# A change to a kernel

A Trainium2 kernel in Tile. Each change is traced through the code before it is run; then its result is given, and at the end why.

## The inputs

From the reference program:

~~~python
kernel_name = 'mk_recurrent_d1_jaxref_r8_0770d9'
_drawn_inputs = setup_inputs
def setup_inputs(seed: int=0):
    np.random.seed(seed)
    _w = jnp.asarray
    def _L0_attn_setup():
        import jax, jax.numpy as jnp
        import numpy as np
        K_FACTOR = 0.5
        key = jax.random.key(seed)
        k1, k2, k3, k4 = jax.random.split(key, 4)
        B, S, H, I = (1, 256, 512, 1376)
        x = jax.random.normal(k1, (B, S, H), dtype=jnp.float32)
        w_gate = jax.random.normal(k2, (I, H), dtype=jnp.float32) * 0.02
        w_up = jax.random.normal(k3, (I, H), dtype=jnp.float32) * 0.02
        w_down = jax.random.normal(k4, (H, I), dtype=jnp.float32) * 0.02
        return {'x': x, 'w_gate': w_gate, 'w_up': w_up, 'w_down': w_down}
    _L0_attn_in = _L0_attn_setup()
    def _L0_ffn_setup():
        import jax, jax.numpy as jnp
        import numpy as np
        DIM = 512
        INTER = 128
        E = 16
        GROUPS = 4
        LIM = 2
        K = 2
        SHARED_INTER = 2 * INTER
        SCALE = 1.0
        key = jax.random.key(seed)
        ks = jax.random.split(key, 16)
        def n(k, shape, s=0.02):
            return jax.random.normal(k, shape, jnp.float32) * s
        return {'x': jax.random.normal(ks[0], (1, 256, DIM), jnp.float32), 'router_w': n(ks[1], (DIM, E)), 'router_b': n(ks[2], (E,)), 'router_bias': n(ks[3], (E,), 1.0), 'ew1': n(ks[4], (E, DIM, INTER)), 'eb1': n(ks[5], (E, INTER)), 'ew2': n(ks[6], (E, DIM, INTER)), 'eb2': n(ks[7], (E, INTER)), 'ew3': n(ks[8], (E, INTER, DIM)), 'eb3': n(ks[9], (E, DIM)), 'sw1': n(ks[10], (DIM, SHARED_INTER)), 'sb1': n(ks[11], (SHARED_INTER,)), 'sw2': n(ks[12], (DIM, SHARED_INTER)), 'sb2': n(ks[13], (SHARED_INTER,)), 'sw3': n(ks[14], (SHARED_INTER, DIM)), 'sb3': n(ks[15], (DIM,))}
    _L0_ffn_in = _L0_ffn_setup()
    _d = {'L0_attn_x': _L0_attn_in['x'], 'L0_attn_w_gate': _L0_attn_in['w_gate'], 'L0_attn_w_up': _L0_attn_in['w_up'], 'L0_attn_w_down': _L0_attn_in['w_down'], 'L0_ffn_router_w': _L0_ffn_in['router_w'], 'L0_ffn_router_b': _L0_ffn_in['router_b'], 'L0_ffn_router_bias': _L0_ffn_in['router_bias'], 'L0_ffn_ew1': _L0_ffn_in['ew1'], 'L0_ffn_eb1': _L0_ffn_in['eb1'], 'L0_ffn_ew2': _L0_ffn_in['ew2'], 'L0_ffn_eb2': _L0_ffn_in['eb2'], 'L0_ffn_ew3': _L0_ffn_in['ew3'], 'L0_ffn_eb3': _L0_ffn_in['eb3'], 'L0_ffn_sw1': _L0_ffn_in['sw1'], 'L0_ffn_sb1': _L0_ffn_in['sb1'], 'L0_ffn_sw2': _L0_ffn_in['sw2'], 'L0_ffn_sb2': _L0_ffn_in['sb2'], 'L0_ffn_sw3': _L0_ffn_in['sw3'], 'L0_ffn_sb3': _L0_ffn_in['sb3']}
    _x0 = _d['L0_attn_x']
    _d['L0_attn_x'] = jax.random.normal(jax.random.fold_in(jax.random.key(seed), 1), (4, 256, 512), dtype=_x0.dtype)
    del _x0
    return _d
def setup_inputs(seed=0):
    import zlib
    import numpy as np
    out = dict(_drawn_inputs(seed))
    spreads = {}
    factors = {}
    for name, (base, spread) in spreads.items():
        noise = np.random.default_rng([zlib.crc32(name.encode()), seed]).standard_normal(out[name].shape)
        drawn = base * np.exp(spread * noise) if base else spread * noise
        out[name] = jnp.asarray(drawn.astype(out[name].dtype))
    for name, factor in factors.items():
        out[name] = (out[name] * factor).astype(out[name].dtype)
    return out
~~~

## The kernel

This version passes the check below.

~~~python
from contextlib import ExitStack
import concourse.bass as bass
import concourse.tile as tile
from concourse import mybir
from concourse.bass import ts
from concourse.masks import make_identity
from concourse._compat import with_exitstack
F32 = mybir.dt.float32
F16 = mybir.dt.float16
BF16 = mybir.dt.bfloat16
I32 = mybir.dt.int32
AF = mybir.ActivationFunctionType
ALU = mybir.AluOpType
AX = mybir.AxisListType
PSUM = bass.MemoryType.PSUM
DRAM = bass.MemoryType.DRAM
P = 128
H = 512
HC = H // P
I = 1376
IC = (I + P - 1) // P
K_DROP = I // 2
N_TOK = 1024
HALF = 512
TPH = HALF // P
E = 16
NG = 4
EPG = E // NG
NCH = E + 2
EPS = 1e-5
NEG = -3.0e38
COLS = [(0, 512), (512, 512), (1024, I - 1024)]
@with_exitstack
def swiglu_topk_gated_by_moe_kernel(
    ctx: ExitStack,
    tc: tile.TileContext,
    x: bass.AP,
    wg: bass.AP,
    wu: bass.AP,
    wd: bass.AP,
    wexp: bass.AP,
    bcols: bass.AP,
    b3: bass.AP,
    rw: bass.AP,
    rb: bass.AP,
    rbias: bass.AP,
    out: bass.AP,
):
    nc = tc.nc
    const = ctx.enter_context(tc.tile_pool(name="const", bufs=1))
    big = ctx.enter_context(tc.tile_pool(name="big", bufs=1))
    rows = ctx.enter_context(tc.tile_pool(name="rows", bufs=1))
    work = ctx.enter_context(tc.tile_pool(name="work", bufs=2))
    small = ctx.enter_context(tc.tile_pool(name="small", bufs=2))
    route = ctx.enter_context(tc.tile_pool(name="route", bufs=1))
    dram = ctx.enter_context(tc.tile_pool(name="dram", bufs=2, space=DRAM))
    ps = ctx.enter_context(tc.tile_pool(name="ps", bufs=4, space=PSUM))
    ps_y = ctx.enter_context(tc.tile_pool(name="ps_y", bufs=4, space=PSUM))
    def psum(name):
        return ps.tile([P, 512], F32, tag="mm", name=name)
    NT = N_TOK // P
    x_sb = big.tile([P, NT, H], F32, tag="x", name="x_sb")
    for t in range(NT):
        nc.sync.dma_start(x_sb[:, t, :], x[ts(t, P), :])
    wg_sb = big.tile([P, HC, I], F32, tag="wg", name="wg_sb")
    for c in range(HC):
        nc.sync.dma_start(wg_sb[:, c, :], wg[ts(c, P), :])
    rw_sb = const.tile([P, HC, E], F32, tag="rw", name="rw_sb")
    nc.gpsimd.dma_start(rw_sb, rw)
    rb_sb = const.tile([P, E], F32, tag="rb", name="rb_sb")
    nc.gpsimd.dma_start(rb_sb, rb.partition_broadcast(P))
    rbias_sb = const.tile([P, E], F32, tag="rbias", name="rbias_sb")
    nc.gpsimd.dma_start(rbias_sb, rbias.partition_broadcast(P))
    bcols_sb = const.tile([P, 2 * NCH], F32, tag="bcols", name="bcols_sb")
    nc.gpsimd.dma_start(bcols_sb, bcols)
    b3_sb = const.tile([E + 1, H], F32, tag="b3", name="b3_sb")
    nc.gpsimd.dma_start(b3_sb, b3)
    wu_sb = big.tile([P, HC, I], F32, tag="wu", name="wu_sb")
    wd_sb = big.tile([P, IC, H], F32, tag="wd", name="wd_sb")
    def load_down_weights():
        for c in range(HC):
            nc.gpsimd.dma_start(wu_sb[:, c, :], wu[ts(c, P), :])
        full = I // P
        nc.gpsimd.dma_start(
            wd_sb[:, :full, :], wd[: full * P, :].rearrange("(c p) h -> p c h", p=P)
        )
        nc.gpsimd.dma_start(wd_sb[: I - full * P, full, :], wd[full * P :, :])
    ident = const.tile([P, P], F32, tag="ident", name="ident")
    make_identity(nc, ident)
    eps_sb = const.tile([P, 1], F32, tag="eps", name="eps_sb")
    nc.vector.memset(eps_sb, EPS)
    order = const.tile([P, E], F32, tag="order", name="order")
    nc.gpsimd.iota(
        order, [[-1, E]], base=E, channel_multiplier=0, allow_small_or_imprecise_dtypes=True
    )
    ones = const.tile([P, I], BF16, tag="ones", name="ones")
    nc.gpsimd.memset(ones, 1.0)
    xnT = big.tile([P, HC, N_TOK], F32, tag="xnT", name="xnT")
    mv = const.tile([P, NT, 2], F32, tag="mv", name="mv")
    rstd = const.tile([P, NT], F32, tag="rstd", name="rstd")
    def layernorm(half):
        t0 = half * TPH
        for t in range(t0, t0 + TPH):
            st = small.tile([P, 6], F32, tag="st", name=f"st{t}")
            nc.vector.bn_stats(st, x_sb[:, t, :])
            nc.vector.bn_aggr(mv[:, t, :], st)
        r = rstd[:, t0 : t0 + TPH]
        var = mv[:, t0 : t0 + TPH, 1]
        ve = small.tile([P, TPH], F32, tag="ve", name=f"ve{half}")
        nc.vector.tensor_single_scalar(ve, var, EPS, ALU.add)
        sd = small.tile([P, TPH], F32, tag="sd", name=f"sd{half}")
        nc.scalar.activation(sd, var, AF.Sqrt, bias=eps_sb)
        r0 = small.tile([P, TPH], F32, tag="r0", name=f"r0_{half}")
        nc.vector.reciprocal(r0, sd)
        q = small.tile([P, TPH], F32, tag="q", name=f"q{half}")
        nc.vector.tensor_mul(q, r0, r0)
        nc.vector.tensor_mul(q, q, ve)
        nc.vector.tensor_scalar(q, q, -0.5, 1.5, ALU.mult, ALU.add)
        nc.vector.tensor_mul(r, r0, q)
        for t in range(t0, t0 + TPH):
            xn = work.tile([P, H], F32, tag="h", name=f"xn{t}", bufs=3)
            nc.vector.tensor_scalar(
                xn, x_sb[:, t, :], mv[:, t, 0:1], rstd[:, t : t + 1], ALU.subtract, ALU.mult
            )
            pt = psum(f"pt{t}")
            for c in range(HC):
                nc.tensor.transpose(pt[:, ts(c, P)], xn[:, ts(c, P)], ident)
            nc.scalar.copy(xnT[:, :, ts(t, P)], pt.rearrange("p (c n) -> p c n", c=HC))
    def bc(ap, n):
        return ap.unsqueeze(2).to_broadcast([P, TPH, n])
    def top2(v, n, tag):
        w = order[:, E - n :].unsqueeze(1).to_broadcast([P, TPH, n])
        marks = []
        for step in range(2):
            m = route.tile([P, TPH], F32, tag="tm", name=f"tm{tag}{step}")
            nc.vector.tensor_reduce(m, v, AX.X, ALU.max)
            pr = route.tile([P, TPH, n], F32, tag=f"pr{n}", name=f"pr{tag}{step}")
            nc.vector.tensor_tensor(pr, v, bc(m, n), ALU.is_equal)
            nc.vector.tensor_tensor(pr, pr, w, ALU.mult)
            f = route.tile([P, TPH], F32, tag="tf", name=f"tf{tag}{step}")
            nc.vector.tensor_reduce(f, pr, AX.X, ALU.max)
            oh = route.tile([P, TPH, n], F32, tag=f"oh{n}_{step}", name=f"oh{tag}{step}")
            nc.vector.tensor_tensor(oh, pr, bc(f, n), ALU.is_equal)
            marks.append(oh)
            if step == 0:
                v2 = route.tile([P, TPH, n], F32, tag=f"v2{n}", name=f"v2{tag}")
                nc.vector.scalar_tensor_tensor(v2, oh, NEG, v, ALU.mult, ALU.add)
                v = v2
        both = route.tile([P, TPH, n], F32, tag=f"both{n}", name=f"both{tag}")
        nc.vector.tensor_add(both, marks[0], marks[1])
        return both
    def router(half):
        t0 = half * TPH
        pl = psum(f"pl{half}")
        lv = pl[:, : TPH * E].rearrange("p (t e) -> p t e", t=TPH)
        for j in range(TPH):
            for c in range(HC):
                nc.tensor.matmul(
                    lv[:, j, :],
                    xnT[:, c, ts(t0 + j, P)],
                    rw_sb[:, c, :],
                    start=(c == 0),
                    stop=(c == HC - 1),
                )
        lg = route.tile([P, TPH, E], F32, tag="lg", name=f"lg{half}")
        nc.vector.tensor_tensor(
            lg, lv, rb_sb.unsqueeze(1).to_broadcast([P, TPH, E]), ALU.add
        )
        mx = route.tile([P, TPH], F32, tag="mx", name=f"mx{half}")
        nc.vector.tensor_reduce(mx, lg, AX.X, ALU.max)
        nc.vector.tensor_tensor(lg, lg, bc(mx, E), ALU.subtract)
        sc = route.tile([P, TPH, E], F32, tag="sc", name=f"sc{half}")
        nc.scalar.activation(sc, lg, AF.Exp)
        sm = route.tile([P, TPH], F32, tag="sm", name=f"sm{half}")
        nc.vector.tensor_reduce(sm, sc, AX.X, ALU.add)
        nc.vector.reciprocal(sm, sm)
        nc.vector.tensor_tensor(sc, sc, bc(sm, E), ALU.mult)
        nc.vector.tensor_tensor(
            sc, sc, rbias_sb.unsqueeze(1).to_broadcast([P, TPH, E]), ALU.add
        )
        gm = route.tile([P, TPH, NG], F32, tag="gm", name=f"gm{half}")
        nc.vector.tensor_reduce(
            gm, sc.rearrange("p t (g e) -> p t g e", g=NG), AX.X, ALU.max
        )
        keep = top2(gm, NG, f"g{half}")
        nc.vector.tensor_scalar(keep, keep, -1.0, -NEG, ALU.add, ALU.mult)
        mk = route.tile([P, TPH, E], F32, tag="mk", name=f"mk{half}")
        nc.vector.tensor_tensor(
            mk.rearrange("p t (g e) -> p (t g) e", g=NG),
            sc.rearrange("p t (g e) -> p (t g) e", g=NG),
            keep.rearrange("p t g -> p (t g)").unsqueeze(2).to_broadcast([P, TPH * NG, EPG]),
            ALU.add,
        )
        gate = top2(mk, E, f"e{half}")
        nc.vector.tensor_mul(gate, gate, sc)
        pg = psum(f"pg{half}")
        for j in range(TPH):
            nc.tensor.transpose(pg[:E, ts(j, P)], gate[:, j, :], ident)
        gT = small.tile([E + 1, HALF], F32, tag="gT", name=f"gT{half}")
        nc.vector.memset(gT, 1.0)
        nc.vector.tensor_copy(gT[:E, :], pg[:E, :])
        gd = dram.tile([E, HALF], F32, tag="gd", name=f"gd{half}")
        nc.sync.dma_start(gd, gT[:E, :])
        return gT, gd
    def gate_proj(t):
        s = rows.tile([P, I], F32, tag="s", name=f"s{t}", bufs=5)
        a = rows.tile([P, I], F32, tag="a", name=f"a{t}", bufs=4)
        for lo, n in COLS:
            pz = psum(f"pz{t}_{lo}")
            for c in range(HC):
                nc.tensor.matmul(
                    pz[:, :n],
                    xnT[:, c, ts(t, P)],
                    wg_sb[:, c, lo : lo + n],
                    start=(c == 0),
                    stop=(c == HC - 1),
                )
            nc.scalar.activation(s[:, lo : lo + n], pz[:, :n], AF.Silu)
        nc.vector.tensor_single_scalar(
            a.bitcast(I32), s.bitcast(I32), 0x7FFFFFFF, ALU.bitwise_and
        )
        return s, a
    class Search:
        def __init__(self, tiles, on_act, name):
            self.tiles, self.on_act, self.name = tiles, on_act, name
            self.cand = small.tile([P, len(tiles)], I32, tag=f"cand{on_act}", name=f"cand{name}")
            nc.vector.memset(self.cand.bitcast(F32), 2.0)
            self.bit = 30
        def count(self, i, cnt, c):
            junk = work.tile([P, I], BF16, tag="junk_d", name=f"jd{self.name}_{i}", bufs=1)
            nc.vector.tensor_scalar(
                junk, self.tiles[i], c, None, ALU.is_lt, ALU.add, accum_out=cnt
            )
        def step(self):
            b = self.bit
            if b < 0:
                return
            self.bit -= 1
            n = len(self.tiles)
            cnt = small.tile([P, n], F32, tag=f"cnt{self.on_act}", name=f"cnt{self.name}_{b}")
            cf = self.cand.bitcast(F32)
            for i in range(n):
                if self.on_act:
                    junk = work.tile([P, I], BF16, tag="junk_a", name=f"ja{self.name}_{b}_{i}", bufs=1)
                    nc.scalar.activation(
                        junk,
                        self.tiles[i],
                        AF.Sign,
                        bias=cf[:, i : i + 1],
                        scale=-1.0,
                        accum_out=cnt[:, i : i + 1],
                    )
                else:
                    self.count(i, cnt[:, i : i + 1], cf[:, i : i + 1])
            most = float(2 * (K_DROP - 1) - I if self.on_act else K_DROP - 1)
            flip = small.tile([P, n], I32, tag=f"flip{self.on_act}", name=f"flip{self.name}_{b}")
            nc.vector.tensor_scalar(flip, cnt, most, float(2**b), ALU.is_gt, ALU.mult)
            if b:
                nc.vector.scalar_tensor_tensor(
                    self.cand, flip, 1 << (b - 1), self.cand, ALU.bitwise_or, ALU.bitwise_xor
                )
            else:
                nc.vector.tensor_tensor(self.cand, self.cand, flip, ALU.bitwise_xor)
        def finish(self):
            while self.bit >= 0:
                self.step()
            n = len(self.tiles)
            if self.on_act:
                one = small.tile([P, n], I32, tag="one", name=f"one{self.name}")
                nc.vector.memset(one, 1)
                nxt = small.tile([P, n], I32, tag="nxt", name=f"nxt{self.name}")
                nc.vector.tensor_tensor(nxt, self.cand, one, ALU.add)
                cnt = small.tile([P, n], F32, tag="cntx", name=f"cntx{self.name}")
                for i in range(n):
                    self.count(i, cnt[:, i : i + 1], nxt.bitcast(F32)[:, i : i + 1])
                up = small.tile([P, n], I32, tag="up", name=f"up{self.name}")
                nc.vector.tensor_single_scalar(up, cnt, float(K_DROP - 1), ALU.is_le)
                nc.vector.tensor_tensor(self.cand, self.cand, up, ALU.add)
            return self.cand.bitcast(F32)
    def drop_smallest(t, s, a, thr):
        junk = work.tile([P, I], BF16, tag="junk_d", name=f"jl{t}", bufs=1)
        below = small.tile([P, 1], F32, tag="below", name=f"below{t}")
        nc.vector.tensor_scalar(junk, a, thr, None, ALU.is_lt, ALU.add, accum_out=below)
        nc.vector.tensor_single_scalar(below, below, float(-K_DROP), ALU.add)
        eq = work.tile([P, I], F16, tag="eq", name=f"eq{t}", bufs=1)
        nc.vector.tensor_scalar(eq, a, thr, None, ALU.is_equal)
        run = work.tile([P, I], F16, tag="run", name=f"run{t}", bufs=1)
        nc.vector.tensor_tensor_scan(run, ones, eq, below, ALU.mult, ALU.add)
        nc.vector.scalar_tensor_tensor(eq, run, 0.0, eq, ALU.is_gt, ALU.mult)
        nc.vector.scalar_tensor_tensor(run, a, thr, eq, ALU.is_gt, ALU.max)
        nc.gpsimd.tensor_tensor(s, s, run, ALU.mult)
    def load_expert(half, e):
        w = work.tile([P, 3 * H], F32, tag="wexp", name=f"wexp{half}_{e}")
        nc.sync.dma_start(w, wexp[e])
        return w
    def moe(half, gT, gd, each):
        cols = slice(half * HALF, (half + 1) * HALF)
        y = []
        for j in range(TPH):
            py = ps_y.tile([P, H], F32, tag="y", name=f"py{half}_{j}")
            nc.tensor.matmul(py, gT[:, ts(j, P)], b3_sb, start=True, stop=False)
            y.append(py)
        def up(e):
            w = load_expert(half, e)
            gb = None
            if e < E:
                gb = work.tile([P, HALF], F32, tag="gb", name=f"gb{half}_{e}", bufs=3)
                nc.sync.dma_start(gb, gd[e].partition_broadcast(P))
            pa, pb = psum(f"pa{half}_{e}"), psum(f"pb{half}_{e}")
            for k, pk in enumerate((pa, pb)):
                for c in range(HC):
                    nc.tensor.matmul(
                        pk,
                        w[:, k * H + c * P : k * H + (c + 1) * P],
                        xnT[:, c, cols],
                        start=(c == 0),
                        stop=(c == HC - 1),
                    )
            h = work.tile([P, HALF], F32, tag="h", name=f"h{half}_{e}", bufs=3)
            nc.scalar.activation(h, pa, AF.Silu, bias=bcols_sb[:, e : e + 1])
            nc.vector.scalar_tensor_tensor(
                h, pb, bcols_sb[:, NCH + e : NCH + e + 1], h, ALU.add, ALU.mult
            )
            if gb is not None:
                nc.gpsimd.tensor_tensor(h, h, gb, ALU.mult)
            return w, h
        def down(e, w, h):
            for j in range(TPH):
                nc.tensor.matmul(
                    y[j], h[:, ts(j, P)], w[:, 2 * H :], start=False, stop=(e == NCH - 1)
                )
        prev = None
        for e in range(NCH):
            cur = up(e)
            each(e)
            if prev is not None:
                down(e - 1, *prev)
            prev = cur
        down(NCH - 1, *prev)
        g = []
        for j in range(TPH):
            gj = work.tile([P, H], F32, tag="g", name=f"g{half}_{j}", bufs=TPH)
            nc.scalar.activation(gj, y[j], AF.Silu)
            g.append(gj)
        return g
    def up_down(t, s, g):
        for lo, n in COLS:
            pu = psum(f"pu{t}_{lo}")
            for c in range(HC):
                nc.tensor.matmul(
                    pu[:, :n],
                    xnT[:, c, ts(t, P)],
                    wu_sb[:, c, lo : lo + n],
                    start=(c == 0),
                    stop=(c == HC - 1),
                )
            nc.vector.tensor_mul(s[:, lo : lo + n], s[:, lo : lo + n], pu[:, :n])
        sT = work.tile([P, IC, P], F32, tag="sT", name=f"sT{t}", bufs=1)
        for c0 in range(0, IC, 4):
            n = min(4, IC - c0)
            pt = psum(f"ps{t}_{c0}")
            for c in range(c0, c0 + n):
                w = min(P, I - c * P)
                nc.tensor.transpose(pt[:w, ts(c - c0, P)], s[:, c * P : c * P + w], ident)
            full = min(n, I // P - c0)
            nc.scalar.copy(
                sT[:, c0 : c0 + full, :],
                pt[:, : full * P].rearrange("p (c n) -> p c n", c=full),
            )
            if full < n:
                w = I - (c0 + full) * P
                nc.scalar.copy(sT[:w, c0 + full, :], pt[:w, ts(full, P)])
        po = psum(f"po{t}")
        for c in range(IC):
            w = min(P, I - c * P)
            nc.tensor.matmul(
                po, sT[:w, c, :], wd_sb[:w, c, :], start=(c == 0), stop=(c == IC - 1)
            )
        nc.vector.tensor_mul(g, po, g)
        nc.gpsimd.tensor_tensor(g, g, x_sb[:, t, :], ALU.add)
        nc.sync.dma_start(out[ts(t, P), :], g)
    for half in range(2):
        layernorm(half)
    load_down_weights()
    routed = [router(half) for half in range(2)]
    S, A = {}, {}
    def half_moe(half):
        t0 = half * TPH
        searches = [
            Search([A[t0], A[t0 + 1]], False, f"d{half}"),
            Search([A[t0 + 2], A[t0 + 3]], True, f"a{half}"),
        ]
        def each(e):
            if e < E:
                for _ in range(2):
                    for q in searches:
                        q.step()
            elif e == E:
                for i, q in enumerate(searches):
                    thr = q.finish()
                    for k in range(2):
                        t = t0 + 2 * i + k
                        drop_smallest(t, S[t], A[t], thr[:, k : k + 1])
        return moe(half, *routed[half], each)
    for t in range(TPH):
        S[t], A[t] = gate_proj(t)
    g0 = half_moe(0)
    for j in range(TPH):
        up_down(j, S[j], g0[j])
        S[TPH + j], A[TPH + j] = gate_proj(TPH + j)
    g1 = half_moe(1)
    for j in range(TPH):
        up_down(TPH + j, S[TPH + j], g1[j])
def _layout(inputs):
    import numpy as np
    a = {k: np.asarray(v) for k, v in inputs.items()}
    def experts(routed, shared):
        sh = shared.reshape(H, 2, P).transpose(1, 0, 2)
        w = np.concatenate([routed, sh], 0)
        return w.reshape(NCH, HC, P, P).transpose(0, 2, 1, 3).reshape(NCH, P, H)
    w3 = np.concatenate([a["L0_ffn_ew3"], a["L0_ffn_sw3"].reshape(2, P, H)], 0)
    wexp = np.concatenate(
        [
            experts(a["L0_ffn_ew1"], a["L0_ffn_sw1"]),
            experts(a["L0_ffn_ew2"], a["L0_ffn_sw2"]),
            w3,
        ],
        2,
    )
    bcols = np.concatenate(
        [
            a["L0_ffn_eb1"],
            a["L0_ffn_sb1"].reshape(2, P),
            a["L0_ffn_eb2"],
            a["L0_ffn_sb2"].reshape(2, P),
        ],
        0,
    ).T
    arrays = {
        "x": a["L0_attn_x"].reshape(N_TOK, H),
        "wg": a["L0_attn_w_gate"].T,
        "wu": a["L0_attn_w_up"].T,
        "wd": a["L0_attn_w_down"].T,
        "wexp": wexp,
        "bcols": bcols,
        "b3": np.concatenate([a["L0_ffn_eb3"], a["L0_ffn_sb3"][None]], 0),
        "rw": a["L0_ffn_router_w"].reshape(HC, P, E).transpose(1, 0, 2),
        "rb": a["L0_ffn_router_b"],
        "rbias": a["L0_ffn_router_bias"],
    }
    return {k: np.ascontiguousarray(v) for k, v in arrays.items()}
def kernel(**inputs):
    import concourse.bacc as _bacc
    import concourse.tile as _tile
    from concourse import mybir as _mybir
    from concourse.bass_utils import run_bass_kernel_spmd as _run
    nc = _bacc.Bacc("TRN2", target_bir_lowering=False, num_devices=1)
    arrays, args = {}, []
    for name, a in _layout(inputs).items():
        arrays[f"in_{name}_dram"] = a
        args.append(
            nc.dram_tensor(f"in_{name}_dram", a.shape, _mybir.dt.from_np(a.dtype), kind="ExternalInput").ap()
        )
    args.append(nc.dram_tensor("out_0_dram", (N_TOK, H), F32, kind="ExternalOutput").ap())
    with _tile.TileContext(nc) as tc:
        swiglu_topk_gated_by_moe_kernel(tc, *args)
    r = _run(nc, [arrays], core_ids=[0])
    return r.results[0]["out_0_dram"].reshape(inputs["L0_attn_x"].shape)
~~~

## The check

Each version is built for the chip and then run in the instruction-level simulator with its race detector on. The run must end, and the outputs must be finite and agree with the reference within bounds. A version can fail by a data race, a semaphore race, a deadlock, NaN or inf, wrong values, a read of memory that it has not written, or a refusal by the build. The simulator fills memory that was never written with NaN and refuses most reads of bytes that still belong to an earlier tile. Tile gives a tile its slot at its first write; tiles of one tag take their slots in the order in which the code first writes them, while other ready work may be reordered; a deadlock over slots is found when the kernel is built. The race detector takes semaphore waits and drains, with what follows from them, as order. Queue order serves between TensorE's matmuls and transposes, except in the row-tile case below; on another engine it does not order a compute instruction's write after an earlier compute instruction's read, whatever the distance. It also counts as data races, when nothing orders them, two engines on one PSUM bank and 32-partition quadrant, reads included; two matmuls from different row tiles of one tiling mode into one bank and quadrant; and two Pool instructions in which different Q7 cores both read or both write the same 16 partitions, the cores being counted from each operand's start partition. A wait on an engine's compute instruction covers its earlier compute instructions. Most reads of SBUF or PSUM bytes last written under another tensor's name are refused, padding included.

## Change 1, to the kernel above

~~~diff
--- before.py
+++ after.py
@@ -30,8 +30,16 @@
 EPS = 1e-5
 NEG = -3.0e38
 COLS = [(0, 512), (512, 512), (1024, I - 1024)]
+AIM = K_DROP + 3.5
+C0 = 0.78
+DENS = 0.6135
+NEAR = 3.6**2
+GAINS = (1.0, 1.0, 0.5, 0.5)
+ROW_BUFS = 6
+SLOTS = 2
+GW = I + E
 @with_exitstack
-def swiglu_topk_gated_by_moe_kernel(
+def general_path(
     ctx: ExitStack,
     tc: tile.TileContext,
     x: bass.AP,
@@ -411,6 +419,456 @@
     g1 = half_moe(1)
     for j in range(TPH):
         up_down(TPH + j, S[TPH + j], g1[j])
+@with_exitstack
+def quick_path(
+    ctx: ExitStack,
+    tc: tile.TileContext,
+    x: bass.AP,
+    wg: bass.AP,
+    wu: bass.AP,
+    wd: bass.AP,
+    wexp: bass.AP,
+    bcols: bass.AP,
+    b3: bass.AP,
+    rw: bass.AP,
+    rb: bass.AP,
+    rbias: bass.AP,
+    out: bass.AP,
+    flag: bass.AP,
+):
+    nc = tc.nc
+    NT = N_TOK // P
+    const = ctx.enter_context(tc.tile_pool(name="const", bufs=1))
+    big = ctx.enter_context(tc.tile_pool(name="big", bufs=1))
+    rows = ctx.enter_context(tc.tile_pool(name="rows", bufs=1))
+    work = ctx.enter_context(tc.tile_pool(name="work", bufs=2))
+    small = ctx.enter_context(tc.tile_pool(name="small", bufs=2))
+    route = ctx.enter_context(tc.tile_pool(name="route", bufs=1))
+    dram = ctx.enter_context(tc.tile_pool(name="dram", bufs=1, space=DRAM))
+    ps = ctx.enter_context(tc.tile_pool(name="ps", bufs=8, space=PSUM))
+    def psum(name):
+        return ps.tile([P, 512], F32, tag="mm", name=name)
+    def load_x(t, again=""):
+        xt = work.tile([P, H], F32, tag="x", name=f"x{again}{t}", bufs=3)
+        nc.sync.dma_start(xt, x[ts(t, P), :])
+        return xt
+    wg_sb = big.tile([P, IC * H], F32, tag="wgd", name="wg_sb")[:, : HC * GW].rearrange(
+        "p (c n) -> p c n", c=HC
+    )
+    wg_v = wg.rearrange("(c p) n -> p c n", p=P)
+    def load_wg(k):
+        lo, n = COLS[k]
+        nc.sync.dma_start(wg_sb[:, :, lo : lo + n], wg_v[:, :, lo : lo + n])
+    X = {0: load_x(0)}
+    load_wg(0)
+    for t in range(1, 4):
+        X[t] = load_x(t)
+    load_wg(1)
+    nc.sync.dma_start(wg_sb[:, :, I:], rw)
+    load_wg(2)
+    rb_sb = const.tile([P, E], F32, tag="rb", name="rb_sb")
+    nc.gpsimd.dma_start(rb_sb, rb.partition_broadcast(P))
+    rbias_sb = const.tile([P, E], F32, tag="rbias", name="rbias_sb")
+    nc.gpsimd.dma_start(rbias_sb, rbias.partition_broadcast(P))
+    bcols_sb = const.tile([P, 2 * NCH], F32, tag="bcols", name="bcols_sb")
+    nc.gpsimd.dma_start(bcols_sb, bcols)
+    b3_sb = const.tile([E + 1, H], F32, tag="b3", name="b3_sb")
+    nc.gpsimd.dma_start(b3_sb, b3)
+    ident = const.tile([P, P], F32, tag="ident", name="ident")
+    make_identity(nc, ident)
+    eps_sb = const.tile([P, 1], F32, tag="eps", name="eps_sb")
+    nc.vector.memset(eps_sb, EPS)
+    ones = const.tile([P, P], F32, tag="ones", name="ones")
+    nc.gpsimd.memset(ones, 1.0)
+    def iota(n, step, base, mult, name):
+        v = const.tile([P, n], F32, tag=name, name=name)
+        nc.gpsimd.iota(
+            v, [[step, n]], base=base, channel_multiplier=mult, allow_small_or_imprecise_dtypes=True
+        )
+        return v
+    order = iota(E, -1, E, 0, "order")
+    iota8 = iota(8, 1, K_DROP, 0, "iota8")
+    rowid = iota(3, 1, 3 * P * E, 3, "rowid")
+    expid = iota(1, 0, E, 0, "expid")
+    xnT = big.tile([P, HC, N_TOK], F32, tag="xnT", name="xnT")
+    mv = const.tile([P, NT, 2], F32, tag="mv", name="mv")
+    rstd = const.tile([P, NT], F32, tag="rstd", name="rstd")
+    def layernorm(t0, n):
+        for t in range(t0, t0 + n):
+            st = small.tile([P, 6], F32, tag="st", name=f"st{t}")
+            nc.vector.bn_stats(st, X[t])
+            nc.vector.bn_aggr(mv[:, t, :], st)
+        r = rstd[:, t0 : t0 + n]
+        var = mv[:, t0 : t0 + n, 1]
+        ve = small.tile([P, n], F32, tag="ve", name=f"ve{t0}")
+        nc.vector.tensor_single_scalar(ve, var, EPS, ALU.add)
+        sd = small.tile([P, n], F32, tag="sd", name=f"sd{t0}")
+        nc.scalar.activation(sd, var, AF.Sqrt, bias=eps_sb)
+        r0 = small.tile([P, n], F32, tag="r0", name=f"r0_{t0}")
+        nc.vector.reciprocal(r0, sd)
+        q = small.tile([P, n], F32, tag="q", name=f"q{t0}")
+        nc.vector.tensor_mul(q, r0, r0)
+        nc.vector.tensor_mul(q, q, ve)
+        nc.vector.tensor_scalar(q, q, -0.5, 1.5, ALU.mult, ALU.add)
+        nc.vector.tensor_mul(r, r0, q)
+        for t in range(t0, t0 + n):
+            xn = work.tile([P, H], F32, tag="xn", name=f"xn{t}")
+            nc.vector.tensor_scalar(
+                xn, X[t], mv[:, t, 0:1], rstd[:, t : t + 1], ALU.subtract, ALU.mult
+            )
+            pt = psum(f"pt{t}")
+            for c in range(HC):
+                nc.tensor.transpose(pt[:, ts(c, P)], xn[:, ts(c, P)], ident)
+            nc.scalar.copy(xnT[:, :, ts(t, P)], pt.rearrange("p (c n) -> p c n", c=HC))
+    lg = route.tile([P, NT, E], F32, tag="lg", name="lg")
+    asum = const.tile([P, NT], F32, tag="asum", name="asum")
+    S, A = {}, {}
+    def gate(t, k):
+        lo, n = COLS[k]
+        w = n + E if k == 2 else n
+        if k == 0:
+            S[t] = rows.tile([P, I], F32, tag=f"s{t}", name=f"s{t}")
+        pz = psum(f"pz{t}_{lo}")
+        for c in range(HC):
+            nc.tensor.matmul(
+                pz[:, :w],
+                xnT[:, c, ts(t, P)],
+                wg_sb[:, c, lo : lo + w],
+                start=(c == 0),
+                stop=(c == HC - 1),
+            )
+        nc.scalar.activation(S[t][:, lo : lo + n], pz[:, :n], AF.Silu)
+        if k == 2:
+            nc.vector.tensor_tensor(lg[:, t, :], pz[:, n : n + E], rb_sb, ALU.add)
+            A[t] = row(f"a{t}")[:, :I]
+            nc.scalar.activation(A[t], S[t], AF.Abs, accum_out=asum[:, t : t + 1])
+    def row(name):
+        return rows.tile([P, IC * P], F32, tag="row", name=name, bufs=ROW_BUFS)
+    bad = const.tile([P, NT + 1], F32, tag="bad", name="bad")
+    class Search:
+        def __init__(self, t0, n):
+            self.t0, self.n = t0, n
+            self.c = small.tile([P, n], F32, tag="c", name=f"c{t0}")
+            mean = asum[:, t0 : t0 + n]
+            nc.vector.tensor_single_scalar(self.c, mean, C0 / I, ALU.mult)
+            self.slope = small.tile([P, n], F32, tag="slope", name=f"slope{t0}")
+            nc.vector.tensor_single_scalar(self.slope, mean, -1.0 / (DENS * I * I), ALU.mult)
+        def step(self, k):
+            t0, n = self.t0, self.n
+            d = small.tile([P, n], F32, tag="d", name=f"d{t0}_{k}")
+            for i in range(n):
+                junk = work.tile([P, I], BF16, tag="junk_a", name=f"ja{t0}_{k}_{i}", bufs=1)
+                nc.scalar.activation(
+                    junk, A[t0 + i], AF.Sign, bias=self.c[:, i : i + 1], scale=-1.0,
+                    accum_out=d[:, i : i + 1],
+                )
+            nc.vector.tensor_scalar(d, d, 0.5, I / 2 - AIM, ALU.mult, ALU.add)
+            m = small.tile([P, n], F32, tag="m", name=f"m{t0}_{k}")
+            nc.vector.tensor_mul(m, d, d)
+            nc.vector.scalar_tensor_tensor(m, m, NEAR, self.slope, ALU.is_gt, ALU.mult)
+            nc.vector.scalar_tensor_tensor(d, d, GAINS[k], m, ALU.mult, ALU.mult)
+            nc.vector.tensor_add(self.c, self.c, d)
+        def last(self):
+            t0, n = self.t0, self.n
+            self.cnt = small.tile([P, n], F32, tag="cnt", name=f"cnt{t0}")
+            self.v = small.tile([P, n, 8], F32, tag="v", name=f"v{t0}")
+            for i in range(n):
+                w = row(f"w{t0 + i}")[:, :I]
+                nc.vector.tensor_scalar(
+                    w, A[t0 + i], self.c[:, i : i + 1], None, ALU.is_lt, ALU.add,
+                    accum_out=self.cnt[:, i : i + 1],
+                )
+                nc.vector.scalar_tensor_tensor(
+                    w, A[t0 + i], self.c[:, i : i + 1], A[t0 + i], ALU.is_lt, ALU.mult
+                )
+                nc.vector.max(self.v[:, i, :], w)
+        def thresholds(self):
+            t0, n = self.t0, self.n
+            def b8(ap):
+                return ap.unsqueeze(2).to_broadcast([P, n, 8])
+            hit = small.tile([P, n, 8], F32, tag="hit", name=f"hit{t0}")
+            nc.vector.tensor_tensor(
+                hit, iota8.unsqueeze(1).to_broadcast([P, n, 8]), b8(self.cnt), ALU.is_equal
+            )
+            nc.vector.tensor_mul(hit, hit, self.v)
+            self.thr = small.tile([P, n], F32, tag="thr", name=f"thr{t0}")
+            nc.vector.tensor_reduce(self.thr, hit, AX.X, ALU.add)
+            nc.vector.tensor_tensor(hit, self.v, b8(self.thr), ALU.is_gt)
+            over = small.tile([P, n], F32, tag="over", name=f"over{t0}")
+            nc.vector.tensor_reduce(over, hit, AX.X, ALU.add)
+            nc.vector.scalar_tensor_tensor(
+                over, over, float(K_DROP), self.cnt, ALU.add, ALU.is_equal
+            )
+            nc.vector.scalar_tensor_tensor(over, self.thr, 0.0, over, ALU.is_gt, ALU.mult)
+            nc.vector.tensor_scalar(bad[:, t0 : t0 + n], over, -1.0, 1.0, ALU.mult, ALU.add)
+        def mask(self, i):
+            t = self.t0 + i
+            nc.vector.scalar_tensor_tensor(
+                S[t], A[t], self.thr[:, i : i + 1], S[t], ALU.is_gt, ALU.mult
+            )
+    def expert_tiles(name):
+        w12 = work.tile([P, 2 * H], F32, tag="w12", name=f"w12{name}")
+        w3 = work.tile([P, H], F32, tag="w3", name=f"w3{name}", bufs=4)
+        return w12, w3
+    def bc(ap, n):
+        return ap.unsqueeze(2).to_broadcast([P, NT, n])
+    def top2(v, n, tag):
+        w = order[:, E - n :].unsqueeze(1).to_broadcast([P, NT, n])
+        marks = []
+        for step in range(2):
+            m = route.tile([P, NT], F32, tag="tm", name=f"tm{tag}{step}")
+            nc.vector.tensor_reduce(m, v, AX.X, ALU.max)
+            pr = route.tile([P, NT, n], F32, tag=f"pr{n}", name=f"pr{tag}{step}")
+            nc.vector.tensor_tensor(pr, v, bc(m, n), ALU.is_equal)
+            nc.vector.tensor_tensor(pr, pr, w, ALU.mult)
+            f = route.tile([P, NT], F32, tag="tf", name=f"tf{tag}{step}")
+            nc.vector.tensor_reduce(f, pr, AX.X, ALU.max)
+            oh = route.tile([P, NT, n], F32, tag=f"oh{n}_{step}", name=f"oh{tag}{step}")
+            nc.vector.tensor_tensor(oh, pr, bc(f, n), ALU.is_equal)
+            marks.append(oh)
+            if step == 0:
+                v2 = route.tile([P, NT, n], F32, tag=f"v2{n}", name=f"v2{tag}")
+                nc.vector.scalar_tensor_tensor(v2, oh, NEG, v, ALU.mult, ALU.add)
+                v = v2
+        both = route.tile([P, NT, n], F32, tag=f"both{n}", name=f"both{tag}")
+        nc.vector.tensor_add(both, marks[0], marks[1])
+        return both
+    def scores():
+        mx = route.tile([P, NT], F32, tag="mx", name="mx")
+        nc.vector.tensor_reduce(mx, lg, AX.X, ALU.max)
+        nc.vector.tensor_tensor(lg, lg, bc(mx, E), ALU.subtract)
+        sc = route.tile([P, NT, E], F32, tag="sc", name="sc")
+        nc.scalar.activation(sc, lg, AF.Exp)
+        sm = route.tile([P, NT], F32, tag="sm", name="sm")
+        nc.vector.tensor_reduce(sm, sc, AX.X, ALU.add)
+        nc.vector.reciprocal(sm, sm)
+        nc.vector.tensor_tensor(sc, sc, bc(sm, E), ALU.mult)
+        nc.vector.tensor_tensor(
+            sc, sc, rbias_sb.unsqueeze(1).to_broadcast([P, NT, E]), ALU.add
+        )
+        return sc
+    def router():
+        sc = scores()
+        gm = route.tile([P, NT, NG], F32, tag="gm", name="gm")
+        nc.vector.tensor_reduce(
+            gm, sc.rearrange("p t (g e) -> p t g e", g=NG), AX.X, ALU.max
+        )
+        keep = top2(gm, NG, "g")
+        nc.vector.tensor_scalar(keep, keep, -1.0, -NEG, ALU.add, ALU.mult)
+        mk = route.tile([P, NT, E], F32, tag="mk", name="mk")
+        nc.vector.tensor_tensor(
+            mk.rearrange("p t (g e) -> p (t g) e", g=NG),
+            sc.rearrange("p t (g e) -> p (t g) e", g=NG),
+            keep.rearrange("p t g -> p (t g)").unsqueeze(2).to_broadcast([P, NT * NG, EPG]),
+            ALU.add,
+        )
+        both = top2(mk, E, "e")
+        pc = psum("pc")
+        nc.tensor.matmul(
+            pc[:, : NT * E], ones, both.rearrange("p t e -> p (t e)"), start=True, stop=True
+        )
+        use = route.tile([P, E], F32, tag="use", name="use")
+        nc.vector.tensor_reduce(
+            use, pc[:, : NT * E].rearrange("p (t e) -> p e t", t=NT), AX.X, ALU.add
+        )
+        nc.vector.scalar_tensor_tensor(use, use, 0.0, order, ALU.is_gt, ALU.mult)
+        first = route.tile([P, 8], F32, tag="first", name="first")
+        nc.vector.max(first, use)
+        nc.vector.tensor_single_scalar(
+            bad[:, NT : NT + 1], first[:, SLOTS : SLOTS + 1], 0.0, ALU.is_gt
+        )
+        back = route.tile([P, SLOTS], F32, tag="back", name="back")
+        nc.vector.tensor_single_scalar(back, first[:, :SLOTS], -3.0 * P, ALU.mult)
+        wrow = route.tile([P, SLOTS, 3], I32, tag="wrow", name="wrow")
+        for j in range(SLOTS):
+            nc.vector.tensor_scalar(wrow[:, j, :], rowid, back[:, j : j + 1], None, ALU.add)
+        grow = route.tile([P, SLOTS], I32, tag="grow", name="grow")
+        nc.vector.tensor_scalar(
+            grow, first[:, :SLOTS], -1.0, expid[:, 0:1], ALU.mult, ALU.add
+        )
+        gates = both
+        nc.vector.tensor_mul(gates, both, sc)
+        gT = route.tile([E + 1, N_TOK], F32, tag="gT", name="gT")
+        nc.vector.memset(gT, 1.0)
+        for half in range(2):
+            pg = psum(f"pg{half}")
+            for j in range(4):
+                nc.tensor.transpose(pg[:E, ts(j, P)], gates[:, 4 * half + j, :], ident)
+            nc.vector.tensor_copy(gT[:E, ts(half, 512)], pg[:E, :])
+        gd = dram.tile([E, N_TOK], F32, tag="gd", name="gd")
+        nc.sync.dma_start(gd, gT[:E, :])
+        slots = []
+        for j in range(SLOTS):
+            w = expert_tiles(f"slot{j}")
+            for k, part in enumerate((w[0][:, :H], w[0][:, H:], w[1])):
+                nc.gpsimd.indirect_dma_start(
+                    out=part,
+                    out_offset=None,
+                    in_=wexp.rearrange("e p (k h) -> (e p k) h", k=3),
+                    in_offset=bass.IndirectOffsetOnAxis(ap=wrow[:, j, k : k + 1], axis=0),
+                )
+            gb = rows.tile([P, N_TOK], F32, tag=f"gb{j}", name=f"gb{j}")
+            nc.gpsimd.indirect_dma_start(
+                out=gb,
+                out_offset=None,
+                in_=gd,
+                in_offset=bass.IndirectOffsetOnAxis(ap=grow[:, j : j + 1], axis=0),
+            )
+            mark = route.tile([P, E], F32, tag="mark", name=f"mark{j}")
+            nc.vector.tensor_scalar(mark, use, first[:, j : j + 1], None, ALU.is_equal)
+            b = route.tile([P, 2], F32, tag=f"bs{j}", name=f"bs{j}")
+            for k in range(2):
+                tmp = route.tile([P, E], F32, tag="btmp", name=f"btmp{j}{k}")
+                nc.vector.scalar_tensor_tensor(
+                    tmp, bcols_sb[:, k * NCH : k * NCH + E], 1.0, mark, ALU.mult, ALU.mult,
+                    accum_out=b[:, k : k + 1],
+                )
+            slots.append((w, b[:, 0:1], b[:, 1:2], gb))
+        return gT, slots
+    def up(t):
+        for lo, n in COLS:
+            pu = psum(f"pu{t}_{lo}")
+            for c in range(HC):
+                nc.tensor.matmul(
+                    pu[:, :n],
+                    xnT[:, c, ts(t, P)],
+                    wu_sb[:, c, lo : lo + n],
+                    start=(c == 0),
+                    stop=(c == HC - 1),
+                )
+            nc.vector.tensor_mul(S[t][:, lo : lo + n], S[t][:, lo : lo + n], pu[:, :n])
+    def expert(name, w, b1, b2, gb):
+        h = rows.tile([P, N_TOK], F32, tag=f"h{name}", name=f"h{name}")
+        for half in range(2):
+            cols = ts(half, 512)
+            pa, pb = psum(f"pa{name}_{half}"), psum(f"pb{name}_{half}")
+            for k, pk in enumerate((pa, pb)):
+                for c in range(HC):
+                    nc.tensor.matmul(
+                        pk,
+                        w[0][:, k * H + c * P : k * H + (c + 1) * P],
+                        xnT[:, c, cols],
+                        start=(c == 0),
+                        stop=(c == HC - 1),
+                    )
+            nc.scalar.activation(h[:, cols], pa, AF.Silu, bias=b1)
+            nc.vector.scalar_tensor_tensor(h[:, cols], pb, b2, h[:, cols], ALU.add, ALU.mult)
+            if gb is not None:
+                nc.gpsimd.tensor_tensor(h[:, cols], h[:, cols], gb[:, cols], ALU.mult)
+        return w[1], h
+    def finish(t, gT, ex):
+        xt = load_x(t, "r")
+        py = psum(f"py{t}")
+        nc.tensor.matmul(py, gT[:, ts(t, P)], b3_sb, start=True, stop=False)
+        for i, (w, h) in enumerate(ex):
+            nc.tensor.matmul(
+                py, h[:, ts(t, P)], w, start=False, stop=(i == len(ex) - 1)
+            )
+        g = work.tile([P, H], F32, tag="xn", name=f"g{t}")
+        nc.scalar.activation(g, py, AF.Silu)
+        s = S[t]
+        sT = row(f"sT{t}").rearrange("p (c n) -> p c n", c=IC)
+        for c0 in range(0, IC, 4):
+            n = min(4, IC - c0)
+            pt = psum(f"ps{t}_{c0}")
+            for c in range(c0, c0 + n):
+                w = min(P, I - c * P)
+                nc.tensor.transpose(pt[:w, ts(c - c0, P)], s[:, c * P : c * P + w], ident)
+            full = min(n, I // P - c0)
+            nc.scalar.copy(
+                sT[:, c0 : c0 + full, :],
+                pt[:, : full * P].rearrange("p (c n) -> p c n", c=full),
+            )
+            if full < n:
+                w = I - (c0 + full) * P
+                nc.scalar.copy(sT[:w, c0 + full, :], pt[:w, ts(full, P)])
+        po = psum(f"po{t}")
+        for c in range(IC):
+            w = min(P, I - c * P)
+            nc.tensor.matmul(
+                po, sT[:w, c, :], wd_sb[:w, c, :], start=(c == 0), stop=(c == IC - 1)
+            )
+        nc.vector.tensor_mul(g, po, g)
+        nc.gpsimd.tensor_tensor(g, g, xt, ALU.add)
+        nc.sync.dma_start(out[ts(t, P), :], g)
+    layernorm(0, 2)
+    layernorm(2, 2)
+    for t in range(4, NT):
+        X[t] = load_x(t)
+    wu_sb = big.tile([P, HC, I], F32, tag="wu", name="wu_sb")
+    wu_v = wu.rearrange("(c p) n -> p c n", p=P)
+    for lo, n in COLS:
+        nc.sync.dma_start(wu_sb[:, :, lo : lo + n], wu_v[:, :, lo : lo + n])
+    shared = []
+    for e in range(E, NCH):
+        w = expert_tiles(f"shared{e}")
+        nc.sync.dma_start(w[0], wexp[e, :, : 2 * H])
+        nc.sync.dma_start(w[1], wexp[e, :, 2 * H :])
+        shared.append((w, bcols_sb[:, e : e + 1], bcols_sb[:, NCH + e : NCH + e + 1], None))
+    layernorm(4, 4)
+    for k in range(3):
+        for t in range(4):
+            gate(t, k)
+    qa = Search(0, 4)
+    for t in range(4, NT):
+        for k in range(3):
+            gate(t, k)
+        qa.step(t - 4)
+    wd_sb = big.tile([P, IC * H], F32, tag="wgd", name="wd_sb").rearrange(
+        "p (c n) -> p c n", c=IC
+    )
+    full = I // P
+    nc.sync.dma_start(
+        wd_sb[:, :full, :], wd[: full * P, :].rearrange("(c p) h -> p c h", p=P)
+    )
+    nc.sync.dma_start(wd_sb[: I - full * P, full, :], wd[full * P :, :])
+    gT, routed = router()
+    ex = [expert(f"s{i}", *e) for i, e in enumerate(shared)]
+    qb = Search(4, 4)
+    for t in range(NT):
+        up(t)
+        if t == 1:
+            qa.last()
+        if t == 2:
+            qa.thresholds()
+        if t >= 4:
+            qb.step(t - 4)
+            qa.mask(t - 4)
+    qb.last()
+    qb.thresholds()
+    ex += [expert(f"r{i}", *e) for i, e in enumerate(routed)]
+    for i in range(4):
+        qb.mask(i)
+    for t in range(NT):
+        finish(t, gT, ex)
+    worst = small.tile([P, 1], F32, tag="worst", name="worst")
+    nc.vector.tensor_reduce(worst, bad, AX.X, ALU.add)
+    pf = psum("pf")
+    nc.tensor.matmul(pf[:1, :1], worst, ones[:, 0:1], start=True, stop=True)
+    nc.vector.tensor_single_scalar(flag[:1, :], pf[:1, :1], 0.0, ALU.is_gt)
+def swiglu_topk_gated_by_moe_kernel(
+    tc: tile.TileContext,
+    x: bass.AP,
+    wg: bass.AP,
+    wu: bass.AP,
+    wd: bass.AP,
+    wexp: bass.AP,
+    bcols: bass.AP,
+    b3: bass.AP,
+    rw: bass.AP,
+    rb: bass.AP,
+    rbias: bass.AP,
+    out: bass.AP,
+):
+    nc = tc.nc
+    args = (x, wg, wu, wd, wexp, bcols, b3, rw, rb, rbias, out)
+    with ExitStack() as keep:
+        pool = keep.enter_context(tc.tile_pool(name="flag", bufs=1))
+        flag = pool.tile([P, 1], I32, tag="flag", name="flag")
+        quick_path(tc, *args, flag)
+        v = nc.values_load(flag[0:1, 0:1], min_val=0, max_val=1)
+        with tc.If(v > 0):
+            general_path(tc, *args)
 def _layout(inputs):
     import numpy as np
     a = {k: np.asarray(v) for k, v in inputs.items()}
~~~

### Trace

1. The hunks in order.
 - Constants: adds `AIM`, `C0`, `DENS`, `NEAR`, `GAINS`, `ROW_BUFS = 6`, `SLOTS = 2`, `GW = I + E`. The old kernel is renamed `general_path`.
 - `quick_path` opens pools const, big, rows, work, small, route, dram and ps (8 banks, tag "mm"). New tags include "wgd" (wg, later wd), "x" (bufs=3), "xn", "row" (bufs=6), "w12", "w3" (4), `s0..s7`, `gb0/1`, the `h` tags and `gd` in DRAM.
 - `layernorm(t0, n)`, `gate`, a Newton-like `Search`, `router` with indirect gathers of two experts, `up`, `expert`, `finish`, then the driver and a flag.
 - A new top function runs `quick_path`, loads the flag and puts `general_path` under `tc.If(v > 0)`.

2. SBUF of `quick_path`, bytes per partition. big: 11·512·4 = 22528, xnT 16384, wu 22016, giving 60928. rows: 8·5504 = 44032, row 6·5632 = 33792, gb 8192, h 16384, giving 102400. work: x 6144, xn 4096, junk_a 2752, w12 8192, w3 8192, giving 29376. With 32-byte padding, const is 3744, small 2·672 = 1344, route 9472, flag 32. The total is 207296. The Trainium skill leaves about 208 KiB = 212992, so this fits.
 `general_path`: big 99328, rows 49536, work 49408, const 6048, small 5120, route 2560, giving 212000. The new flag tile brings it to 212032, still below 212992, since the quick pools close with their own exit stack before it opens. PSUM is 8 banks in one function and 4 + 4 in the other.

3. Does `wg_sb` fit its tile? HC·GW = 4·1392 = 5568 elements of 5632. Columns 0..1375 come from `load_wg`, columns 1376..1391 from `rw`. For `k == 2`, `w` = 352 + 16 = 368 columns, all written, inside one bank. Closed.

4. Slots of tag "x": `work.tile([P, H], F32, tag="x", name=f"x{again}{t}", bufs=3)`. The first writes come in code order: x0, x1, x2, x3, x4, x5, x6, x7, then the reloads xr0.. in `finish`.
 - Trip x0..x2: three slots a, b, c are free.
 - x3 takes slot a after x0's last read. The readers of x0 are `bn_stats(st, X[0])` and the `tensor_scalar` that makes xn0, both in `layernorm(0, 2)`. That call reduces over `mv[:, 0:2, 1]`, so it needs only x0 and x1. Of the loads on the sync queue, x0's readers need none of those written after x3's, `load_wg(1)` and later ones. `ident` comes from Pool, not from that queue. x3 proceeds.
 - x4 takes x1's slot, freed in the same call. `layernorm(2, 2)` needs x2 and x3, both resident. x5 takes x2's slot and x6 takes x3's slot.

5. The last load of that series: x7. Slots are then held by x4, x5 and x6, so x7 must take a slot released by one of these three. Who reads x4 last? The driver calls `layernorm(4, 4)`. Its first loop runs t = 4, 5, 6, 7: `nc.vector.bn_stats(st, X[t])` and `bn_aggr(mv[:, t, :], st)`. Then `var = mv[:, t0 : t0 + n, 1]` is mv of tiles 4..7, read whole by `tensor_single_scalar(ve, var, ...)` and by `nc.scalar.activation(sd, var, AF.Sqrt, ...)`. `r0`, `q` and `r = rstd[:, 4:8]` follow as single instructions on width 4. Only afterwards does the second loop read X[4] in `tensor_scalar(xn, X[t], mv[:, t, 0:1], rstd[:, t : t + 1], ...)`.

6. Can x4 be released before x7 is written? Its xn read depends on `rstd`, written by `tensor_mul(r, r0, q)`; that depends on `sd` and `ve`; those read mv[:, 7, 1], written by `bn_aggr` for t = 7; that depends on `bn_stats` of X[7], which reads the bytes of x7's load. x7's load waits for release of x4, x5 or x6.
 The xn reads of x5 and x6 depend on the same `rstd` instruction. So all three holders wait on x7, and x7 waits on a holder. Could reordering break the cycle? Each edge is a data dependency or a slot release, so no order of ready work helps. Could another tile hand over a slot? Tag "x" has only these three, and x0..x3 have already yielded theirs to x3, x4, x5 and x6: seven tiles have used three slots, leaving exactly x4, x5 and x6 live. The cycle is closed and occurs on every schedule.

7. Does the earlier pair hide the same fault? `layernorm(0, 2)` and `layernorm(2, 2)` hold two live tiles at a time, so three slots suffice. Only the width-4 call needs four.

8. Other slot tags, briefly. "row" has six: a0..a7 come first. a6 needs the release of one of a0..a5, but `qa.mask` and `qa.last` are written later, and their `w` rows come after a7 in the order of first writes. a0 is last read in `qa.mask(0)`, at t = 4 of the `up` loop, whereas a6 is written by `gate(6, 2)` earlier in code order. `mask` needs `thr`, hence `qa.last()`, whose `w0` row is first written after a6 and a7. With six slots held by a0..a5, a6 waits for one of them; a0..a3 wait for `thresholds`, which needs `w0`, queued behind a6. a4 and a5 are read by `qb`, whose `c` needs `asum` of a7. This is a second cycle of the same kind, counting a0..a7 as eight live rows against six.

9. Refusals that would come earlier at construction: the new vector operands have at most one PSUM input (`lg` from `pz`, `use` from `pc`), and Pool operands `h`, `gb`, `g` and `xt` are in SBUF. `max` writes eight values. The indirect gathers are issued from Pool, which the Trainium skill names for indirect DMA. The `wexp` gather rows are 512 wide: `wexp` viewed as (e p k) rows, index 3·P·e + 3·p + k, matching `rowid` minus 384·first. Nothing illegal is visible.

10. Weighing: both slot cycles are independent of data and of schedule, and are met while the kernel is scheduled, before any value or race can be observed. Space is sufficient, so no refusal for size precedes them. The forecast is a deadlock over slots, first at the fourth live tile of tag "x" in `layernorm(4, 4)`.

Verdict before the run: it deadlocks (chance of passing: 3 in 100).

### Result

The version deadlocked.

~~~text
DeadlockException: Deadlock detected!
Tile x7_198 (needed by I-199, InstDMACopy from kernel.py::453) is waiting for a slot of tag 'x' of pool 'work' (bufs=3); all of that tag's slots are held by x4_192, x5_194, x6_196.
Tile wd_sb_507 (needed by I-508, InstDMACopy from kernel.py::821) is waiting for a slot of tag 'wgd' of pool 'big' (bufs=1); all of that tag's slots are held by wg_sb_82.
If the tiles on a line above must be live at the same time, raise bufs= for their tag or give some of them another tag.
  line 923, in kernel: with _tile.TileContext(nc) as tc:
~~~

## Trying a fix

Steps 5 and 6 found it: x7_198 waits while x4_192, x5_194 and x6_196 hold tag 'x' (bufs=3). Likely wd_sb_507 waits on wg_sb_82 only downstream, because the gates need xnT. Step 8's second cycle, tag "row", is mended too, by masking a0..a3 before a5.

~~~diff
--- before.py
+++ after.py
@@ -806,5 +806,6 @@
         nc.sync.dma_start(w[1], wexp[e, :, 2 * H :])
         shared.append((w, bcols_sb[:, e : e + 1], bcols_sb[:, NCH + e : NCH + e + 1], None))
-    layernorm(4, 4)
+    layernorm(4, 2)
+    layernorm(6, 2)
     for k in range(3):
         for t in range(4):
@@ -814,5 +815,11 @@
         for k in range(3):
             gate(t, k)
-        qa.step(t - 4)
+        if t == 4:
+            for k in range(4):
+                qa.step(k)
+            qa.last()
+            qa.thresholds()
+            for i in range(4):
+                qa.mask(i)
     wd_sb = big.tile([P, IC * H], F32, tag="wgd", name="wd_sb").rearrange(
         "p (c n) -> p c n", c=IC
@@ -828,11 +835,6 @@
     for t in range(NT):
         up(t)
-        if t == 1:
-            qa.last()
-        if t == 2:
-            qa.thresholds()
         if t >= 4:
             qb.step(t - 4)
-            qa.mask(t - 4)
     qb.last()
     qb.thresholds()
~~~

Width-2 calls let x4 go before x7 is written. In "row", a0..a4 and one w row fill six slots; the masks then free four before a5, and later a4..a7 plus w rows fit. Space stays at 207296 bytes. Masking before the product with pu only commutes two multiplications. The risk left is an untested fault in the gathers, the flag or the conditional path, so a pass is likelier than not. Chance of passing: 66 in 100.

The patched version passed the check.

The patched version passed, so no slot cycle was left at the build; it was not run on a chip. It cures both cycles. Given up is the order that spread `qa.step` over the gates of tiles 4 to 7 and placed `qa.last`, `qa.thresholds` and `qa.mask` in the `up` loop, besides the width-4 statistics of tiles 4 to 7. No run tested the "row" hunks alone, so their need rests on step 8's count.

## Why change 1 failed

The rule is that a tile keeps its slot until its last use, write or read, is done; the need is counted from the code. Before the change, `x_sb` held all eight tiles of x at once, so no load of x waited for a slot; after it, `layernorm(4, 4)` keeps x4 to x7 live together against `bufs=3`.

Tag "row" obeys the same rule, with one addition: first writes go in code order. As the change wrote it, a0 to a7 and then `w0` were live together, nine rows against `ROW_BUFS = 6`. The kernel before the change kept `a` at `bufs=4`, finished each half's search before the next `gate_proj`, and put its scratch under other tags.

On a chip. The build stops while the instructions are being ordered, so no program exists and nothing reaches a chip.

The trace in hindsight. The forecast was right, decided by steps 5 and 6. The space sums of step 2, 207296 and 212032, recount. In step 4, "`ident` comes from Pool" is a guess, because the body of `make_identity` is not printed; the verdict does not need it.

The first result settles the "x" cycle. It does not name tag "row", though the code supports step 8: a6 waits behind a0 to a5 while `w0` comes later.

To carry over. When a load gets a rotating tag and its consumer first reduces over a group of tiles and then rereads each one, check that `bufs` is at least the width of the group in every call, the widest included. Count in the same way any scratch tile of the tag that is written while the group is still live.
